# A change to a kernel

A Trainium2 kernel in raw Bass. Each change is traced through the code before it is run; then its result is given, and at the end why.

## The inputs

The reference program's inputs, by name, type and shape:

~~~text
L0_attn_a_x: float32 [8, 512, 256]
L0_attn_a_w_qkv: float32 [768, 256]
L0_attn_a_w_proj: float32 [256, 256]
L0_attn_a_b_proj: float32 [256]
L0_attn_a_rpe_q_table: float32 [16, 16, 63]
L0_attn_a_rpe_k_table: float32 [16, 16, 63]
L0_attn_a_rpe_v_table: float32 [16, 63, 16]
L0_attn_b_wq: float32 [1024, 256]
L0_attn_b_wk: float32 [1024, 256]
L0_attn_b_wv: float32 [1024, 256]
L0_attn_b_wo: float32 [256, 1024]
L0_attn_b_q_gamma: float32 [1024]
L0_attn_b_k_gamma: float32 [1024]
L0_ffn_gate_w: float32 [16, 256]
L0_ffn_Wg: float32 [16, 1024, 256]
L0_ffn_Wu: float32 [16, 1024, 256]
L0_ffn_Wd: float32 [16, 256, 1024]
L0_ffn_Sg: float32 [512, 256]
L0_ffn_Su: float32 [512, 256]
L0_ffn_Sd: float32 [256, 512]
~~~

## The kernel

This version passes the check below. Parts that the changes do not touch are left out, as marked.

~~~python
from contextlib import ExitStack, contextmanager
import numpy as np
import concourse.bass as bass
from concourse import mybir
F32 = mybir.dt.float32
F32R = mybir.dt.float32r
I32 = mybir.dt.int32
ACT = mybir.ActivationFunctionType
ALU = mybir.AluOpType
AX = mybir.AxisListType
ds = bass.ds
P = 128
B, T, C = 8, 512, 256
NT = T // P
KC = C // P
# ... lines 16 to 28 left out
BC = BH * BD
WINDOW = 128
RMS_EPS = 1e-6
B_SCALE = BD ** -0.5
E = 16
CAP = B * T * 2 // E
CT = CAP // P
I_E = 4 * C
I_S = 2 * C
class Chain:
    def __init__(self, engine, sem, start=0):
        self.engine, self.sem, self.start, self.n = engine, sem, start, 0
    def link(self, instruction):
        instruction.then_inc(self.sem, 1)
        self.n += 1
        self.engine.wait_ge(self.sem, self.start + self.n)
    def mark(self, instruction):
        instruction.then_inc(self.sem, 1)
        self.n += 1
    def settle(self):
        self.engine.wait_ge(self.sem, self.start + self.n)
def hold(engine, sem, value, held):
    engine.wait_ge(sem, value)
    engine.sem_inc(held, 1)
class Store:
# ... lines 54 to 56 left out
    def sb(self, name, shape, dt=F32):
        return self.ctx.enter_context(self.nc.sbuf_tensor(f"{self.tag}_{name}", shape, dt))
    def ps(self, name, shape):
        return self.ctx.enter_context(self.nc.psum_tensor(f"{self.tag}_{name}", shape, F32))
    def sem(self, name):
        self.sems.append(self.ctx.enter_context(self.nc.semaphore(f"{self.tag}_{name}")))
        return self.sems[-1]
    @contextmanager
    def programs(self):
        with self.nc.Block() as block:
            yield block
        with self.nc.Block() as ending:
            @ending.gpsimd
            def _(pool):
# ... lines 71 to 79 left out
def norm_stage(nc, tag, ident_d, x_d, xnT_d, attn=None, x1_d=None, xn_d=None, gate=None, scores=None):
    with ExitStack() as ctx:
# ... lines 82 to 93 left out
        x_in = [s.sem(f"x_in{p}") for p in range(2)]
        chain = s.sem("chain")
        held = s.sem("held")
# ... lines 97 to 100 left out
        xT_ready = s.sem("xT_ready")
# ... lines 102 to 134 left out
        def _(sp):
# ... lines 136 to 141 left out
            def load(n, p):
                sp.dma_start(x[:, p, :, :], by_token(x_d, n)).then_inc(x_in[p], 16)
                if attn:
                    sp.dma_start(o[:, p, :, :], by_token(o_d, n)).then_inc(x_in[p], 16)
# ... lines 146 to 186 left out
        def _(pe):
            pe.wait_ge(const_in, 16 * n_const)
            def first(i, p):
# ... lines 190 to 192 left out
                pe.wait_ge(x_in[p], 16 * n_load * i + 16 * n_load)
# ... lines 194 to 205 left out
            def transpose(i, p):
# ... lines 207 to 209 left out
                for k in range(KC):
                    for t in range(NT):
                        last = nc.tensor.transpose(ps_xT[k][:, t * P:(t + 1) * P], xn[:, p, t, k * P:(k + 1) * P], ident[:, :])
                    last.then_inc(xT_ready, 1)
# ... lines 214 to 236 left out
        def _(act):
            act.sem_inc(xnT_ready, KC)
            def first(i, p):
                n = 2 * i + p
                if attn:
                    for k in range(KC):
                        act.wait_ge(oT_ready, KC * n + k + 1)
                        nc.scalar.copy(oT[:, k, :], ps_oT[k][:, :]).then_inc(oT_copied, 1)
            def copy(i, p):
                n = 2 * i + p
                act.wait_ge(xnT_out[p], 16 * i + 16)
                for k in range(KC):
                    act.wait_ge(xT_ready, KC * n + k + 1)
                    nc.scalar.copy(xnT[:, p, k, :], ps_xT[k][:, :]).then_inc(xnT_ready, 1)
# ... lines 251 to 266 left out
        def _(pool):
# ... lines 268 to 273 left out
        def _(dve):
            FIRST = 2 * NT + (3 if attn else 0)
            SECOND = 3 if gate is not None else 0
            if attn:
                dve.sem_inc(y_taken, 1)
                dve.wait_ge(const_in, 16 * n_const)
            if gate is not None:
                dve.sem_inc(shifted, 1)
            def first(i, p, ch, start=False):
                n = 2 * i + p
                dve.wait_ge(x_in[p], 16 * n_load * i + 16 * n_load)
                if attn:
# ... lines 286 to 291 left out
                    dve.sem_inc(y_taken, 1)
# ... lines 293 to 295 left out
                dve.sem_inc(held, 1)
# ... lines 297 to 299 left out
                nc.vector.tensor_scalar(var[:, :, :], mv[:, :, 1:2], LN_EPS, None, ALU.add).then_inc(mv_ready, 1)
# ... lines 301 to 308 left out
            def second(i, p, ch):
# ... lines 310 to 314 left out
                nc.vector.tensor_tensor(sm[:, :, :], ps_l[:, :, :], mx[:, :, :].to_broadcast([P, NT, E]), ALU.subtract).then_inc(shifted, 1)
# ... lines 316 to 320 left out
            def step(i, p):
                ch = Chain(dve, chain, FIRST + (FIRST + SECOND) * (2 * i + p))
                first(i + p, 1 - p, ch)
                second(i, p, ch)
                assert ch.n == FIRST + SECOND
# ... lines 326 to 331 left out
def route_stage(nc, tag, const, scores, st, thr, slot_token, slot_weight):
    with ExitStack() as ctx:
        s = Store(nc, ctx, tag)
        ident = s.sb("ident", [P, P])
        same = s.sb("same", [P, P])
        before = s.sb("before", [P, P])
# ... lines 338 to 345 left out
        parts = s.sb("parts", [P, 2, T])
        partsT = s.sb("partsT", [P, 2, NT, P])
        count = s.sb("count", [P, 1])
# ... lines 349 to 351 left out
        part = s.sb("part", [P, 3, NT * B, E])
# ... lines 353 to 356 left out
        ps_c = s.ps("ps_c", [P, 1])
# ... lines 358 to 360 left out
        chain = s.sem("chain")
        counted = s.sem("counted")
        summed = s.sem("summed")
# ... lines 364 to 371 left out
        def _(sp):
            for tile, dram in ((ident, "ident"), (same, "same"), (before, "before"), (iota, "iota"), (token, "token")):
                sp.dma_start(tile[:, :], const[dram]).then_inc(const_in, 16)
        @block.tensor
        def _(pe):
            pe.wait_ge(const_in, 16 * 5)
            for r in range(3):
                pe.wait_ge(counted, r + 1)
                table = same if r == 0 else before
                nc.tensor.matmul(ps_c[:, :], table[:, :], count[:, :], start=True, stop=True).then_inc(summed, 1)
# ... lines 382 to 399 left out
        def _(dve):
            ch = Chain(dve, chain)
            rounds = [0]
            def total(count_of, op, scalar):
                nc.vector.tensor_scalar(work[:, :], count_of, scalar, None, op, op1=ALU.add, accum_out=count[:, :]).then_inc(counted, 1)
                rounds[0] += 1
                dve.wait_ge(summed, rounds[0])
# ... lines 407 to 415 left out
            ch.link(nc.vector.scalar_tensor_tensor(sel[:, :], st[:, :], thr[:, :], equal[:, :], ALU.is_gt, ALU.add))
            total(sel[:, :], ALU.mult, 1.0)
            ch.link(nc.vector.tensor_copy(offset[:, :], ps_c[:, :]))
            ch.link(nc.vector.tensor_tensor_scan(pos[:, :], ones[:, :], sel[:, :], offset[:, :], ALU.mult, ALU.add))
            ch.link(nc.vector.tensor_tensor(pos[:, :], pos[:, :], sel[:, :], ALU.mult))
            ch.link(nc.vector.tensor_scalar(pos[:, :], pos[:, :], -1.0, None, ALU.add))
# ... lines 422 to 424 left out
            nc.vector.tensor_copy(parts[:, :, :], posi[:, :, :]).then_inc(parts_ready, 1)
# ... lines 426 to 430 left out
            ch.link(nc.vector.tensor_tensor(hit[:, :, :], slot_tile.unsqueeze(2).to_broadcast([P, NT * P, CT]),
                                            iota[:, 0:CT].unsqueeze(1).to_broadcast([P, NT * P, CT]), ALU.is_equal))
            sc = scores[:, :, :, :].rearrange("p t b e -> p (t b e)")
            flat = lambda k: part[:, k, :, :].rearrange("p m e -> p (m e)")
            ch.mark(nc.vector.tensor_copy(part[:, 0, :, :], token[:, :].unsqueeze(2).to_broadcast([P, NT * B, E])))
            ch.link(nc.vector.tensor_single_scalar(flat(1).bitcast(I32), sc.bitcast(I32), HIGH_BITS, ALU.bitwise_and))
            ch.link(nc.vector.tensor_tensor(flat(2), sc, flat(1), ALU.subtract))
            def one_hot(e, q):
                low = partsT[:, 1, :, :].rearrange("p t (b e) -> p (t b) e", e=E)[:, :, ds(e, 1)]
                mine = hit[:, :, :].rearrange("p (m e) c -> p m e c", e=E)[:, :, ds(e, 1), :].rearrange("p m a c -> p m (a c)")
                for k in range(3):
                    nc.vector.tensor_tensor(value[:, q, :, k, :], mine, part[:, k, :, ds(e, 1)].to_broadcast([P, NT * B, CT]), ALU.mult).then_inc(value_ready, 1)
# ... lines 443 to 445 left out
            def take(e, q):
                dve.wait_ge(found_ready, e + 1)
                nc.vector.tensor_copy(found[:, ds(e, 1), :].rearrange("p a s -> p (a s)"), ps_f[q][:, :]).then_inc(taken, 1)
            dve.sem_inc(taken, 2)
            one_hot(0, 0)
            one_hot(1, 1)
            with nc.vector.Fori(0, E // 2 - 1) as i:
# ... lines 453 to 460 left out
            nc.vector.tensor_tensor(slot_weight[:, :, :], slot_weight[:, :, :], ps_s[:, :, 2, :], ALU.add)
BITS = [1 << k for k in range(30, -1, -1)] + [0]
def threshold_dve(nc, dve, ch, n, t, summed, counted):
    st, thr, bits, cand, got, work, count, ps_c = t
    dve.wait_ge(summed, (len(BITS) if n is None else n) + 1)
    ch.link(nc.vector.tensor_scalar(got[:, :], ps_c[:, :], CAP - 0.5, cand[:, :], ALU.is_ge, ALU.mult))
    ch.link(nc.vector.tensor_tensor(thr[:, :], thr[:, :], got[:, :], ALU.max))
    if n is not None:
        ch.link(nc.vector.tensor_tensor(cand[:, :].bitcast(I32), thr[:, :].bitcast(I32), bits[:, ds(n, 1)], ALU.bitwise_or))
        nc.vector.tensor_scalar(work[:, :], st[:, :], cand[:, :], None, ALU.is_ge, op1=ALU.add, accum_out=count[:, :]).then_inc(counted, 1)
def threshold_pe(nc, pe, n, same, count, ps_c, counted, summed):
    pe.wait_ge(counted, n + 1)
    nc.tensor.matmul(ps_c[:, :], same[:, :], count[:, :], start=True, stop=True).then_inc(summed, 1)
def split_piece(nc, ch, masked, x, high, rest):
    ch.link(nc.vector.tensor_single_scalar(masked.bitcast(I32), x.bitcast(I32), HIGH_BITS, ALU.bitwise_and))
# ... lines 476 to 520 stand in the diff
        ident = s.sb("ident", [P, P])
        same = s.sb("same", [P, P])
        bits = s.sb("bits", [P, len(BITS)], I32)
        cand = s.sb("cand", [P, 1])
        got = s.sb("got", [P, 1])
# ... lines 526 to 535 stand in the diff
        table_in = s.sem("table_in")
        st_ready = s.sem("st_ready")
        counted = s.sem("counted")
        summed = s.sem("summed")
        w_in = s.sem("w_in")
# ... lines 541 to 556 stand in the diff
                sp.dma_start(xT[:, p, :, :], by_channel(xnT_d, n)).then_inc(xT_in[p], 16)
                sp.dma_start(x[:, p, :, :], by_token(x_d, n)).then_inc(x_in[p], 16)
            for tile, name in ((ident, "ident"), (same, "same"), (bits, "bits")):
                sp.dma_start(tile[:, :], const[name]).then_inc(table_in, 16)
            sp.dma_start(gT[:, :, :], gT_d).then_inc(w_in, 16)
            sp.dma_start(uT[:, :, :], uT_d).then_inc(w_in, 16)
            load(0, 0)
            load(1, 1)
# ... lines 565 to 571 stand in the diff
                    load(n + 2, p)
            with nc.sync.Fori(0, B // 2 - 1) as i:
                store(i, 0, True)
                store(i, 1, True)
            store(B // 2 - 1, 0, False)
            store(B // 2 - 1, 1, False)
            for p in range(2):
                sp.wait_ge(y_out[p], 16 * (B // 2))
        @block.tensor
        def _(pe):
            pe.wait_ge(table_in, 16 * 3)
# ... lines 583 to 611 stand in the diff
            dve.wait_ge(table_in, 16 * 3)
# ... lines 613 to 711 stand in the diff
                nc.gpsimd.tensor_copy(index[:, q, :], slot_token[:, ds(e, 1), :].rearrange("p a c -> p (a c)")).then_inc(index_ready, 1)
                hold(pool, index_ready, e + 1, held)
                for t in range(CT):
                    nc.gpsimd.indirect_dma_start(xg[:, q, t, :], None, rows_xn, bass.IndirectOffsetOnAxis(index[:, q, t:t + 1], 0),
                                                 bounds_check=B * T - 1).then_inc(gathered[q], 16)
            def step(i, q, more, first=False):
                e = 2 * i + q
                if not first or q:
                    hold(pool, added[1 - q], DONE * (i + q), held)
                if more:
# ... lines 722 to 728 stand in the diff
            step(0, 0, True, first=True)
            step(0, 1, True, first=True)
            with nc.gpsimd.Fori(1, E // 2 - 1) as i:
                step(i, 0, True)
                step(i, 1, True)
            step(E // 2 - 1, 0, True)
            step(E // 2 - 1, 1, False)
            for q in range(2):
                pool.wait_ge(added[q], DONE * (E // 2))
        @block.tensor
# ... lines 739 to 825 stand in the diff
        place = sum(x[0] != "scores" for x in order[:order.index(("scores", k))]) + lag
        out.insert(min(place, len(order) - len(lags)) + k, ("scores", k))
    return out
WINDOW_ORDER = [
    ("out_T", 0), ("scores", 0), ("out_T", 1), ("scores", 1), ("out", 0), ("probs_T", 0), ("probs_T", 1), ("q", 0),
    ("scores", 2), ("q", 1), ("values", 0), ("probs_T", 2), ("values", 1), ("probs_T", 3), ("k", 0),
    ("scores", 3), ("k", 1), ("values", 2), ("probs_T", 4), ("v", 0), ("values", 3), ("q_T", 0), ("probs_T", 5),
# ... lines 833 to 838 left out
def window_stage(nc, tag, const, x_d, xnT_d, wqT_d, wkT_d, wvT_d, woT_d, gamma_d, bias_d, y_d):
    CH = BC // P
    HALVES = 2
    HW = BC // HALVES
    with ExitStack() as ctx:
        s = Store(nc, ctx, tag)
        ident = s.sb("ident", [P, P])
        wT = {kind: [s.sb(f"w{kind}_{part}", [P, KC, BC], F32R) for part in ("high", "rest")] for kind in ("q", "k", "v")}
        woT = s.sb("woT", [P, CH, C])
# ... lines 848 to 850 left out
        xT = s.sb("xT", [P, 2, KC, P])
        xs = [s.sb(f"x_{part}", [P, 2, KC, P], F32R) for part in ("high", "rest")]
        masked = s.sb("masked", [P, HW])
        x = s.sb("x", [P, 2, C])
        raw = s.sb("raw", [P, 2, BC])
# ... lines 856 to 874 left out
        ps_s = [[s.ps(f"ps_s{q}{r}", [P, 2, 2 * P]) for r in range(2)] for q in range(2)]
        ps_p = [s.ps(f"ps_p{q}", [P, 2, 2, P]) for q in range(2)]
        ps_o = s.ps("ps_o", [P, HW])
        ps_w = s.ps("ps_w", [P, HW])
        w_in = {kind: s.sem(f"w_in_{kind}") for kind in ("q", "k", "v")}
        early_in = s.sem("early_in")
        late_in = s.sem("late_in")
        xT_in = [s.sem(f"xT_in{p}") for p in range(2)]
        x_in = [s.sem(f"x_in{p}") for p in range(2)]
        y_out = [s.sem(f"y_out{p}") for p in range(2)]
        chain = s.sem("chain")
        held = s.sem("held")
        half_set = s.sem("half_set")
        w_split = s.sem("w_split")
        x_split = s.sem("x_split")
# ... lines 890 to 907 left out
        def steps(b, t, first, last, order=WINDOW_ORDER):
# ... lines 909 to 927 left out
        def section_number(b, t, kind, k):
            early = isinstance(b, int) and b == 0 and t < 2
# ... lines 930 to 945 left out
        def _(sp):
            def load_xT(b, t):
                sp.dma_start(xT[:, t % 2, :, :], xnT_d[ds(b, 1)].rearrange("a p k t -> p (a k) t")[:, :, t * P:(t + 1) * P]).then_inc(xT_in[t % 2], 16)
# ... lines 949 to 953 left out
            def unit(b, t, first, last):
# ... lines 955 to 962 left out
                sp.dma_start(x[:, t % 2, :], tokens(x_d, b, t)).then_inc(x_in[t % 2], 16)
            load_xT(0, 0)
            for tile, dram, sem in ((w_whole["q"], wqT_d, w_in["q"]), (ident, const["ident"], early_in), (gamma, gamma_d, early_in),
                                    (w_whole["k"], wkT_d, w_in["k"]), (w_whole["v"], wvT_d, w_in["v"]), (bias, bias_d, late_in), (woT, woT_d, late_in)):
                sp.dma_start(tile[tuple(slice(None) for _ in tile.shape)], dram).then_inc(sem, 16)
# ... lines 968 to 974 left out
        def _(pe):
            pe.sem_inc(transposed, 2)
            pe.sem_inc(valued, 2)
            pe.wait_ge(early_in, 16 * 2)
            def section(kind, k, n, b, t):
# ... lines 980 to 982 left out
                if kind in ("q", "k", "v"):
                    if kind == "q" and k == 0:
                        pe.wait_ge(x_split, w + 1)
                    if k == 0:
                        pe.wait_ge(w_split, 1 + ("q", "k", "v").index(kind))
                    terms = [(c, x_part, w_part) for c in range(KC) for x_part, w_part in ((1, 0), (0, 0), (0, 1))]
# ... lines 989 to 991 left out
                elif kind in ("q_T", "k_T"):
                    which = 0 if kind == "q_T" else 1
                    pe.wait_ge(normed_ready, 2 * w + which + 3)
# ... lines 995 to 1049 left out
        def _(act):
            act.sem_inc(exped, 4)
            def section(kind, k, n, b, t):
# ... lines 1053 to 1055 left out
                if kind in ("q", "k"):
                    which = 0 if kind == "q" else 1
                    nc.scalar.activation(square[:, :], ps_w[:, :], ACT.Square, accum_out=ss[:, which, k:k + 1]).then_inc(squared, 1)
                    return
                by_chunk = ps_w[:, :].rearrange("p (c t) -> p c t", t=P)
                if kind == "v":
                    copy = nc.scalar.copy(v[:, t, k * HW:(k + 1) * HW], ps_w[:, :])
                elif kind == "q_T":
                    copy = nc.scalar.copy(qT[:, t % 2, 4 * k:4 * k + 4, :], by_chunk)
                elif kind == "k_T":
                    copy = nc.scalar.copy(kT[:, 4 * k:4 * k + 4, t * P:(t + 1) * P], by_chunk)
                else:
                    copy = nc.scalar.copy(oT[:, 4 * k:4 * k + 4, :], by_chunk)
                copy.then_inc(emptied, 1)
# ... lines 1070 to 1091 left out
        def _(pool):
            nc.gpsimd.memset(minus_half[:, :], -0.5).then_inc(half_set, 1)
            pool.sem_inc(normed_ready, 2)
            pool.wait_ge(half_set, 1)
            with nc.gpsimd.Fori(0, NT * B) as w:
# ... lines 1097 to 1099 left out
                for i in range(2):
                    nc.gpsimd.tensor_scalar(normed[:, i, :], raw[:, i, :], rrms[:, i:i + 1], 1.0, ALU.mult, ALU.mult).then_inc(normed_ready, 1)
        @block.vector
        def _(dve):
            dve.sem_inc(biased, 8)
            dve.sem_inc(copied, 2)
            dve.sem_inc(o_taken, 1)
            LINKS = 6
            def split_x(b, t, ch):
                hold(dve, xT_in[t % 2], 16 * uses(b, t), held)
                flat = lambda x: x[:, t % 2, :, :].rearrange("p k t -> p (k t)")
                split_piece(nc, ch, masked[:, 0:KC * P], flat(xT), *[flat(part) for part in xs])
                dve.sem_inc(x_split, 1)
            def section(kind, k, n, b, t, ch):
                w = NT * b + t
                if kind in ("q", "k"):
                    which = 0 if kind == "q" else 1
                    dve.wait_ge(squared, 4 * w + 2 * which + k + 1)
# ... lines 1118 to 1120 left out
                    nc.vector.tensor_tensor(raw[:, which, half], ps_w[:, :], gamma[:, which, half], ALU.mult).then_inc(emptied, 1)
                    if kind == "k" and k == 1:
                        ch.link(nc.vector.tensor_tensor(ms[:, :], ss[:, :, 0], ss[:, :, 1], ALU.add))
                        nc.vector.tensor_scalar(ms[:, :], ms[:, :], 1.0 / BC, RMS_EPS, ALU.mult, ALU.add).then_inc(ms_ready, 1)
# ... lines 1125 to 1190 left out
def relative_stage(nc, tag, const, xnT_d, wT_d, rows_d, table_d, base_d, bins_d, bins_base_d, vbase_d, scratch, o_d):
    Q, K = 0, 1
    W4 = HG * WIN
    with ExitStack() as ctx:
# ... lines 1195 to 1206 left out
        xT = s.sb("xT", [P, KC, T])
        qk = s.sb("qk", [P, 2, T])
        masked = s.sb("masked", [P, T])
        high = s.sb("high", [P, 2, T], F32R)
        rest = s.sb("rest", [P, 2, T], F32R)
# ... lines 1212 to 1246 left out
        chain = s.sem("chain")
        pool_chain = s.sem("pool_chain")
        held = s.sem("held")
        folded = s.sem("folded")
        set_up = s.sem("set_up")
        xT_in = s.sem("xT_in")
# ... lines 1253 to 1264 left out
        summed = s.sem("summed")
# ... lines 1266 to 1280 left out
        def steps(b, g, first, last, order=RELATIVE_ORDER):
# ... lines 1282 to 1312 left out
        def section_number(b, g, kind, k):
            early = isinstance(b, int) and b == 0 and g < 2
# ... lines 1315 to 1321 left out
        def _(sp):
# ... lines 1323 to 1356 left out
        def _(pe):
# ... lines 1358 to 1460 left out
        def _(act):
# ... lines 1462 to 1534 left out
        def _(pool):
# ... lines 1536 to 1557 left out
        def _(dve):
            SETUP = 3
# ... lines 1560 to 1653 left out
def hybrid_block(nc, ins, out):
    def scratch(name, shape):
        return nc.dram_tensor(name, shape, F32, kind="Internal").ap()
    with ExitStack() as ctx:
# ... lines 1658 to 1668 left out
        def mixture(tag, x, y):
            with nc.sbuf_tensor(f"{tag}_st", [P, T], F32) as st, nc.sbuf_tensor(f"{tag}_thr", [P, 1], F32) as thr:
# ... lines 1671 to 1682 left out
def constants():
# ... lines 1684 to 1707 left out
    masked = (dist > 0) | (dist < -WINDOW)
    b_bias = np.where(masked[:, None], f(-1e9 / B_SCALE), slopes[None, :, None] * dist[:, None].astype(f) / f(B_SCALE))
    same = p[:, None] % E == p[None] % E
# ... lines 1711 to 1733 left out
    last = BUCKETS - 1
# ... lines 1735 to 1789 left out
~~~

## The check

Each version is built for the chip and then run in the instruction-level simulator with its race detector on. The run must end, and the outputs must be finite and agree with the reference within bounds. A version can fail by a data race, a semaphore race, a deadlock, NaN or inf, wrong values, a read of memory that it has not written, or a refusal by the build. The simulator fills memory that was never written with NaN and refuses most reads of bytes that still belong to an earlier tile.

## Change 1, to the kernel above

~~~diff
--- before.py
+++ after.py
@@ -476,45 +476,55 @@
     ch.mark(nc.vector.tensor_copy(high, masked))
     ch.mark(nc.vector.tensor_tensor(rest, x, masked, ALU.subtract))
     ch.settle()
-def hidden_pe(nc, pe, n, hidden, x, g, u, ps_g, ps_u, gu_ready, h_ready, between=lambda j: None):
-    for j in range(hidden):
-        q = j % 2
-        pe.wait_ge(h_ready, hidden * n + j + 1)
-        for ps, w in ((ps_g[q], g), (ps_u[q], u)):
-            terms = [(k, a, b) for k in range(KC) for a, b in ((1, 0), (0, 0), (0, 1))]
-            for k, a, b in terms:
-                last = nc.tensor.matmul(ps[:, :], w[a][:, k, j * P:(j + 1) * P], x[b][:, k, :],
-                                        start=((k, a, b) == terms[0]), stop=((k, a, b) == terms[-1]))
-        last.then_inc(gu_ready, 1)
-        between(j)
-def hidden_act(nc, act, n, hidden, ps_g, gelu, gu_ready, h_ready, gelu_ready):
-    for j in range(hidden):
-        act.wait_ge(gu_ready, hidden * n + j + 1)
-        act.wait_ge(h_ready, hidden * n + j + 1)
-        nc.scalar.activation(gelu[:, j % 2, :], ps_g[j % 2][:, :], ACT.Gelu).then_inc(gelu_ready, 1)
-def hidden_dve(nc, dve, n, hidden, ps_u, gelu, hT, gelu_ready, h_ready, between=lambda j: None):
-    for j in range(hidden):
-        dve.wait_ge(gelu_ready, hidden * n + j + 1)
-        nc.vector.tensor_tensor(hT[:, j, :], gelu[:, j % 2, :], ps_u[j % 2][:, :], ALU.mult).then_inc(h_ready, 1)
-        between(j)
-def down_pe(nc, pe, n, hidden, hT, dT, ps_d, h_ready, d_ready, d_taken):
-    pe.wait_ge(h_ready, hidden * n + hidden + 2)
+def rest_of(nc, rest, x, high):
+    return nc.vector.tensor_tensor(rest, x, high.bitcast(F32), ALU.subtract)
+THREE = ((1, 0), (0, 0), (0, 1))
+RING = 4
+LAG = 2
+def hidden_pe(nc, pe, s, slot, x, g, u, j, ps_g, ps_u, gu_ready, h_ready):
+    q = slot % 2
+    pe.wait_ge(h_ready, s + 1)
+    for ps, w in ((ps_g[q], g), (ps_u[q], u)):
+        terms = [(k, a, b) for k in range(KC) for a, b in THREE]
+        for k, a, b in terms:
+            last = nc.tensor.matmul(ps[:, :], w[a][:, k, j * P:(j + 1) * P], x[b][:, k, :],
+                                    start=((k, a, b) == terms[0]), stop=((k, a, b) == terms[-1]))
+    last.then_inc(gu_ready, 1)
+def down_pe(nc, pe, s, slot, h, d, j, hidden, ps_d, hs_ready, down_done):
+    pe.wait_ge(hs_ready, s + 1)
     for t in range(NT):
-        pe.wait_ge(d_taken, NT * n + t + 1)
-        for j in range(hidden):
-            last = nc.tensor.matmul(ps_d[t % 2][:, :], hT[:, j, t * P:(t + 1) * P], dT[:, j, :], start=(j == 0), stop=(j == hidden - 1))
-        last.then_inc(d_ready, 1)
+        for a, b in THREE:
+            last = nc.tensor.matmul(ps_d[t // 2][:, t % 2, :], h[b][:, slot, t * P:(t + 1) * P], d[a][:, j, :],
+                                    start=(j == 0 and t % 2 == 0 and (a, b) == THREE[0]), stop=(j == hidden - 1 and (a, b) == THREE[-1]),
+                                    skip_group_check=True)
+    last.then_inc(down_done, 1)
+def gelu_act(nc, act, s, slot, ps_g, gelu, gu_ready, h_ready, gelu_ready):
+    act.wait_ge(gu_ready, s + 1)
+    act.wait_ge(h_ready, s + 1)
+    nc.scalar.activation(gelu[:, slot % 2, :], ps_g[slot % 2][:, :], ACT.Gelu).then_inc(gelu_ready, 1)
+def high_act(nc, act, s, slot, raw, h, h_ready, down_done, hh_ready):
+    act.wait_ge(h_ready, s + 3)
+    act.wait_ge(down_done, s + 1)
+    nc.scalar.copy(h[0][:, slot, :], raw[:, slot % 2, :]).then_inc(hh_ready, 1)
+def product_dve(nc, dve, s, slot, ps_u, gelu, raw, gelu_ready, hs_ready, h_ready):
+    dve.wait_ge(gelu_ready, s + 1)
+    dve.wait_ge(hs_ready, s + 1)
+    nc.vector.tensor_tensor(raw[:, slot % 2, :], gelu[:, slot % 2, :], ps_u[slot % 2][:, :], ALU.mult).then_inc(h_ready, 1)
+def rest_dve(nc, dve, s, slot, raw, h, hh_ready, hs_ready):
+    dve.wait_ge(hh_ready, s + 1)
+    rest_of(nc, h[1][:, slot, :], raw[:, slot % 2, :], h[0][:, slot, :]).then_inc(hs_ready, 1)
 def shared_stage(nc, tag, const, scores, st, thr, xnT_d, x_d, gT_d, uT_d, dT_d, y_d):
     HB = I_S // P
-    assert HB * B == len(BITS)
+    PIECES = 2 * KC + HB * C // T
+    assert HB * B == len(BITS) and HB == RING
     with ExitStack() as ctx:
         s = Store(nc, ctx, tag)
         gT = s.sb("gT", [P, KC, I_S])
         uT = s.sb("uT", [P, KC, I_S])
         dT = s.sb("dT", [P, HB, C])
-        masked = s.sb("masked", [P, T])
         g = [s.sb(f"g_{part}", [P, KC, I_S], F32R) for part in ("high", "rest")]
         u = [s.sb(f"u_{part}", [P, KC, I_S], F32R) for part in ("high", "rest")]
+        d = [s.sb(f"d_{part}", [P, HB, C], F32R) for part in ("high", "rest")]
         xT = s.sb("xT", [P, 2, KC, T])
         xs = [s.sb(f"x_{part}", [P, 2, KC, T], F32R) for part in ("high", "rest")]
         x = s.sb("x", [P, 2, NT, C])
@@ -526,10 +536,11 @@
         work = s.sb("work", [P, T])
         count = s.sb("count", [P, 1])
         gelu = s.sb("gelu", [P, 2, T])
-        hT = s.sb("hT", [P, 2, HB, T])
+        raw = s.sb("raw", [P, 2, T])
+        h = [s.sb(f"h_{part}", [P, RING, T], F32R) for part in ("high", "rest")]
         ps_g = [s.ps(f"ps_g{q}", [P, T]) for q in range(2)]
         ps_u = [s.ps(f"ps_u{q}", [P, T]) for q in range(2)]
-        ps_d = [s.ps(f"ps_d{q}", [P, C]) for q in range(2)]
+        ps_d = [s.ps(f"ps_d{q}", [P, 2, C]) for q in range(2)]
         ps_t = s.ps("ps_t", [P, T])
         ps_c = s.ps("ps_c", [P, 1])
         search = (st, thr, bits, cand, got, work, count, ps_c)
@@ -541,16 +552,25 @@
         xT_in = [s.sem(f"xT_in{p}") for p in range(2)]
         x_in = [s.sem(f"x_in{p}") for p in range(2)]
         chain = s.sem("chain")
-        held = s.sem("held")
+        w_high = s.sem("w_high")
         w_split = s.sem("w_split")
+        x_high = s.sem("x_high")
         x_split = s.sem("x_split")
         gu_ready = s.sem("gu_ready")
         gelu_ready = s.sem("gelu_ready")
         h_ready = s.sem("h_ready")
-        d_ready = s.sem("d_ready")
+        hh_ready = s.sem("hh_ready")
+        hs_ready = s.sem("hs_ready")
+        down_done = s.sem("down_done")
         d_taken = s.sem("d_taken")
         y_out = [s.sem(f"y_out{p}") for p in range(2)]
         block = ctx.enter_context(s.programs())
+        def weight_pieces():
+            for w, parts in ((gT, g), (uT, u)):
+                for k in range(KC):
+                    yield w[:, k, :], parts[0][:, k, :], parts[1][:, k, :]
+            for j in range(0, HB, 2):
+                yield [w[:, j:j + 2, :].rearrange("p j c -> p (j c)") for w in (dT, *d)]
         @block.sync
         def _(sp):
             def load(n, p):
@@ -565,7 +585,7 @@
             sp.dma_start(dT[:, :, :], dT_d).then_inc(w_in, 16)
             def store(i, p, more):
                 n = 2 * i + p
-                sp.wait_ge(d_taken, NT * n + NT + 2)
+                sp.wait_ge(d_taken, NT * n + NT)
                 sp.dma_start(by_token(y_d, n), x[:, p, :, :]).then_inc(y_out[p], 16)
                 if more:
                     sp.wait_ge(y_out[p], 16 * i + 16)
@@ -583,29 +603,60 @@
             for t in range(NT):
                 last = nc.tensor.transpose(ps_t[:, t * P:(t + 1) * P], scores[:, t, :, :].rearrange("p b e -> p (b e)"), ident[:, :])
             last.then_inc(st_ready, 1)
-            pe.wait_ge(w_in, 16 * 3)
-            pe.wait_ge(w_split, 1)
-            with nc.tensor.Fori(0, B // 2) as i:
-                for p in range(2):
-                    pe.wait_ge(x_split, 2 * i + p + 1)
-                    hidden_pe(nc, pe, 2 * i + p, HB, [x_[:, p, :, :] for x_ in xs], g, u, ps_g, ps_u, gu_ready, h_ready,
-                              lambda j: threshold_pe(nc, pe, HB * (2 * i + p) + j, same, count, ps_c, counted, summed))
-                    down_pe(nc, pe, 2 * i + p, HB, hT[:, p, :, :], dT, ps_d, h_ready, d_ready, d_taken)
+            pe.wait_ge(w_split, PIECES)
+            def down(step, j):
+                if j == 0:
+                    pe.wait_ge(d_taken, step)
+                down_pe(nc, pe, step, j, h, d, j, HB, ps_d, hs_ready, down_done)
+            def batch(i, p, first):
+                n = 2 * i + p
+                pe.wait_ge(x_split, KC * n + KC)
+                for j in range(HB):
+                    step = HB * n + j
+                    hidden_pe(nc, pe, step, j, [part[:, p, :, :] for part in xs], g, u, j, ps_g, ps_u, gu_ready, h_ready)
+                    threshold_pe(nc, pe, step, same, count, ps_c, counted, summed)
+                    if not first or j >= LAG:
+                        down(step - LAG, (j - LAG) % HB)
+            batch(0, 0, True)
+            batch(0, 1, False)
+            with nc.tensor.Fori(1, B // 2) as i:
+                batch(i, 0, False)
+                batch(i, 1, False)
+            for j in range(HB - LAG, HB):
+                down(HB * (B - 1) + j, j)
             threshold_pe(nc, pe, len(BITS), same, count, ps_c, counted, summed)
         @block.scalar
         def _(act):
-            with nc.scalar.Fori(0, B) as n:
-                hidden_act(nc, act, n, HB, ps_g, gelu, gu_ready, h_ready, gelu_ready)
+            act.sem_inc(down_done, RING)
+            def split_x(i, p):
+                act.wait_ge(xT_in[p], 16 * i + 16)
+                for k in range(KC):
+                    nc.scalar.copy(xs[0][:, p, k, :], xT[:, p, k, :]).then_inc(x_high, 1)
+            act.wait_ge(w_in, 16 * 3)
+            for w, high, _ in weight_pieces():
+                nc.scalar.copy(high, w).then_inc(w_high, 1)
+            split_x(0, 0)
+            def batch(i, p, more):
+                for j in range(HB):
+                    step = HB * (2 * i + p) + j
+                    gelu_act(nc, act, step, j, ps_g, gelu, gu_ready, h_ready, gelu_ready)
+                    if more and j == 0:
+                        split_x(i + p, 1 - p)
+                    high_act(nc, act, step, j, raw, h, h_ready, down_done, hh_ready)
+            with nc.scalar.Fori(0, B // 2 - 1) as i:
+                batch(i, 0, True)
+                batch(i, 1, True)
+            batch(B // 2 - 1, 0, True)
+            batch(B // 2 - 1, 1, False)
         @block.vector
         def _(dve):
             dve.sem_inc(h_ready, 2)
-            dve.sem_inc(d_taken, 2)
-            LINKS = 3 * KC + 3 * HB
-            def split_x(ch, i, p):
-                hold(dve, xT_in[p], 16 * i + 16, held)
+            dve.sem_inc(hs_ready, 2)
+            LINKS = 3 * HB
+            def split_x(n, p):
+                dve.wait_ge(x_high, KC * n + KC)
                 for k in range(KC):
-                    split_piece(nc, ch, masked[:, :], xT[:, p, k, :], *[part[:, p, k, :] for part in xs])
-                dve.sem_inc(x_split, 1)
+                    rest_of(nc, xs[1][:, p, k, :], xT[:, p, k, :], xs[0][:, p, k, :]).then_inc(x_split, 1)
             ch = Chain(dve, chain)
             ch.mark(nc.vector.memset(thr[:, :], 0.0))
             ch.mark(nc.vector.memset(cand[:, :], 0.0))
@@ -613,99 +664,103 @@
             dve.wait_ge(st_ready, 1)
             ch.link(nc.vector.tensor_copy(st[:, :], ps_t[:, :]))
             nc.vector.tensor_scalar(work[:, :], st[:, :], cand[:, :], None, ALU.is_ge, op1=ALU.add, accum_out=count[:, :]).then_inc(counted, 1)
-            dve.wait_ge(w_in, 16 * 3)
-            for w, parts in ((gT, g), (uT, u)):
-                for k in range(KC):
-                    split_piece(nc, ch, masked[:, :], w[:, k, :], *[part[:, k, :] for part in parts])
-            dve.sem_inc(w_split, 1)
+            for m, (w, high, rest) in enumerate(weight_pieces()):
+                dve.wait_ge(w_high, m + 1)
+                rest_of(nc, rest, w, high).then_inc(w_split, 1)
             SETUP = ch.n
-            split_x(ch, 0, 0)
-            def step(i, p, more):
+            split_x(0, 0)
+            def finish(n, p, i):
+                dve.wait_ge(x_in[p], 16 * i + 16)
+                dve.wait_ge(down_done, RING + HB * n + HB)
+                for t in range(NT):
+                    nc.vector.tensor_tensor(x[:, p, t, :], x[:, p, t, :], ps_d[t // 2][:, t % 2, :], ALU.add).then_inc(d_taken, 1)
+            def batch(i, p, first=False, more=True):
                 n = 2 * i + p
-                ch = Chain(dve, chain, LINKS * n + SETUP + 3 * KC)
-                hidden_dve(nc, dve, n, HB, ps_u, gelu, hT[:, p, :, :], gelu_ready, h_ready,
-                           lambda j: threshold_dve(nc, dve, ch, HB * n + j, search, summed, counted))
-                if more:
-                    split_x(ch, i + p, 1 - p)
-                dve.wait_ge(x_in[p], 16 * i + 16)
-                for t in range(NT):
-                    dve.wait_ge(d_ready, NT * n + t + 1)
-                    nc.vector.tensor_tensor(x[:, p, t, :], x[:, p, t, :], ps_d[t % 2][:, :], ALU.add).then_inc(d_taken, 1)
-            with nc.vector.Fori(0, B // 2 - 1) as i:
-                step(i, 0, True)
-                step(i, 1, True)
-            step(B // 2 - 1, 0, True)
-            step(B // 2 - 1, 1, False)
+                ch = Chain(dve, chain, LINKS * n + SETUP)
+                for j in range(HB):
+                    step = HB * n + j
+                    product_dve(nc, dve, step, j, ps_u, gelu, raw, gelu_ready, hs_ready, h_ready)
+                    threshold_dve(nc, dve, ch, step, search, summed, counted)
+                    rest_dve(nc, dve, step, j, raw, h, hh_ready, hs_ready)
+                    if more and j == 0:
+                        split_x(n + 1, 1 - p)
+                    if j == LAG - 1 and not first:
+                        finish(n - 1, 1 - p, i + p - 1)
+            batch(0, 0, first=True)
+            batch(0, 1)
+            with nc.vector.Fori(1, B // 2 - 1) as i:
+                batch(i, 0)
+                batch(i, 1)
+            batch(B // 2 - 1, 0)
+            batch(B // 2 - 1, 1, more=False)
+            finish(B - 1, 1, B // 2 - 1)
             threshold_dve(nc, dve, Chain(dve, chain, LINKS * B + SETUP), None, search, summed, counted)
 def expert_stage(nc, tag, ident_d, xn_d, slot_token, slot_weight, gT_d, uT_d, dT_d, y_d):
     HB = I_E // P
     DONE = 16 * CT
+    PIECES = [(m, k, i) for m in (0, 1) for k in range(KC) for i in range(0, I_E, T)] + [(2, 0, i) for i in range(0, HB * C, T)]
+    UP = 2 * KC * I_E // T
+    EACH = len(PIECES)
     rows_xn = xn_d.rearrange("b t c -> (b t) c")
     rows_y = y_d.rearrange("b t c -> (b t) c")
     with ExitStack() as ctx:
         s = Store(nc, ctx, tag)
         ident = s.sb("ident", [P, P])
-        gT = s.sb("gT", [P, 2, KC, I_E])
-        uT = s.sb("uT", [P, 2, KC, I_E])
-        dT = s.sb("dT", [P, 2, HB, C])
-        masked = s.sb("masked", [P, T])
+        whole = [s.sb("gT", [P, KC, I_E]), s.sb("uT", [P, KC, I_E]), s.sb("dT", [P, 1, HB * C])]
         g = [s.sb(f"g_{part}", [P, 2, KC, I_E], F32R) for part in ("high", "rest")]
         u = [s.sb(f"u_{part}", [P, 2, KC, I_E], F32R) for part in ("high", "rest")]
+        d = [s.sb(f"d_{part}", [P, 2, 1, HB * C], F32R) for part in ("high", "rest")]
         index = s.sb("index", [P, 2, CT], I32)
         xg = s.sb("xg", [P, 2, CT, C])
-        xT = s.sb("xT", [P, 2, KC, T])
         xs = [s.sb(f"x_{part}", [P, 2, KC, T], F32R) for part in ("high", "rest")]
         gelu = s.sb("gelu", [P, 2, T])
-        hT = s.sb("hT", [P, HB, T])
+        raw = s.sb("raw", [P, 2, T])
+        h = [s.sb(f"h_{part}", [P, RING, T], F32R) for part in ("high", "rest")]
         eo = s.sb("eo", [P, 2, CT, C])
         ps_x = [s.ps(f"ps_x{k}", [P, T]) for k in range(KC)]
         ps_g = [s.ps(f"ps_g{q}", [P, T]) for q in range(2)]
         ps_u = [s.ps(f"ps_u{q}", [P, T]) for q in range(2)]
-        ps_d = [s.ps(f"ps_d{q}", [P, C]) for q in range(2)]
+        ps_d = [s.ps(f"ps_d{q}", [P, 2, C]) for q in range(2)]
         ident_in = s.sem("ident_in")
-        up_in = [s.sem(f"up_in{q}") for q in range(2)]
-        down_in = [s.sem(f"down_in{q}") for q in range(2)]
+        w_in = [s.sem(f"{m}_in") for m in "gud"]
         held = s.sem("held")
-        chain = s.sem("chain")
+        w_high = s.sem("w_high")
         w_split = s.sem("w_split")
+        x_high = s.sem("x_high")
         x_split = s.sem("x_split")
         index_ready = s.sem("index_ready")
         gathered = [s.sem(f"gathered{q}") for q in range(2)]
         x_T = s.sem("x_T")
-        xT_ready = s.sem("xT_ready")
         gu_ready = s.sem("gu_ready")
         gelu_ready = s.sem("gelu_ready")
         h_ready = s.sem("h_ready")
-        d_ready = s.sem("d_ready")
+        hh_ready = s.sem("hh_ready")
+        hs_ready = s.sem("hs_ready")
+        down_done = s.sem("down_done")
         d_taken = s.sem("d_taken")
         added = [s.sem(f"added{q}") for q in range(2)]
         block = ctx.enter_context(s.programs())
+        X_STEP = 5
+        def piece(q, m):
+            which, k, i = PIECES[m]
+            parts = (g, u, d)[which]
+            return whole[which][:, k, i:i + T], parts[0][:, q, k, i:i + T], parts[1][:, q, k, i:i + T]
+        def pieces_at(j):
+            return range(2 * j, min(2 * j + 2, EACH))
         @block.sync
         def _(sp):
             sp.dma_start(ident[:, :], ident_d).then_inc(ident_in, 16)
-            def load_up(e, q):
-                sp.dma_start(gT[:, q, :, :], gT_d[ds(e, 1)].rearrange("a p k i -> p (a k) i")).then_inc(up_in[q], 16)
-                sp.dma_start(uT[:, q, :, :], uT_d[ds(e, 1)].rearrange("a p k i -> p (a k) i")).then_inc(up_in[q], 16)
-            def load_down(e, q):
-                sp.dma_start(dT[:, q, :, :], dT_d[ds(e, 1)].rearrange("a p k i -> p (a k) i")).then_inc(down_in[q], 16)
-            def step(i, q, up=True):
-                e = 2 * i + q
-                if up:
-                    sp.wait_ge(w_split, e + 2)
-                    load_up(e + 3, 1 - q)
-                sp.wait_ge(d_ready, CT * e + CT)
-                load_down(e + 2, q)
-            load_up(0, 0)
-            load_up(1, 1)
-            load_down(0, 0)
-            load_down(1, 1)
-            sp.wait_ge(w_split, 1)
-            load_up(2, 0)
-            with nc.sync.Fori(0, E // 2 - 2) as i:
-                step(i, 0)
-                step(i, 1)
-            step(E // 2 - 2, 0)
-            step(E // 2 - 2, 1, up=False)
+            def load(e, m):
+                dram = (gT_d, uT_d, dT_d)[m]
+                sp.dma_start(whole[m][:, :, :].rearrange("p k i -> p (k i)"), dram[ds(e, 1)].rearrange("a p k i -> p (a k i)")).then_inc(w_in[m], 16)
+            def next_loads(e):
+                for m, last in enumerate((UP // 2, UP, EACH)):
+                    sp.wait_ge(w_split, EACH * e + last)
+                    load(e + 1, m)
+            for m in range(3):
+                load(0, m)
+            with nc.sync.Fori(0, E - 1) as e:
+                next_loads(e)
         @block.gpsimd
         def _(pool):
             def gather(e, q):
@@ -722,7 +777,7 @@
                     hold(pool, x_T, KC * e + KC, held)
                     gather(e + 1, 1 - q)
                 for t in range(CT):
-                    hold(pool, d_taken, CT * e + t + 3, held)
+                    hold(pool, d_taken, CT * e + t + 1, held)
                     nc.gpsimd.indirect_dma_start(rows_y, bass.IndirectOffsetOnAxis(index[:, q, t:t + 1], 0), eo[:, q, t, :], None,
                                                  bounds_check=B * T - 1, compute_op=ALU.add).then_inc(added[q], 16)
             gather(0, 0)
@@ -739,87 +794,127 @@
         def _(pe):
             def transpose_rows(i, q, e):
                 pe.wait_ge(gathered[q], DONE * i + DONE)
+                pe.wait_ge(x_split, KC * e + KC)
                 for k in range(KC):
                     for t in range(CT):
                         last = nc.tensor.transpose(ps_x[k][:, t * P:(t + 1) * P], xg[:, q, t, k * P:(k + 1) * P], ident[:, :])
                     last.then_inc(x_T, 1)
-            def step(i, q, more):
+            def down(e, q, j, step):
+                if j == 0:
+                    pe.wait_ge(w_split, EACH * e + EACH)
+                    pe.wait_ge(d_taken, CT * e)
+                by_block = [part[:, q, :, :].rearrange("p a (j c) -> p (a j) c", c=C) for part in d]
+                down_pe(nc, pe, step, j % RING, h, by_block, j, HB, ps_d, hs_ready, down_done)
+            def expert(i, q, first=False, more=True):
                 e = 2 * i + q
-                pe.wait_ge(w_split, e + 1)
-                pe.wait_ge(x_split, e + 1)
-                hidden_pe(nc, pe, e, HB, *[[part[:, q, :, :] for part in parts] for parts in (xs, g, u)], ps_g, ps_u, gu_ready, h_ready)
-                if more:
-                    transpose_rows(i + q, 1 - q, e + 1)
-                pe.wait_ge(down_in[q], 16 * i + 16)
-                down_pe(nc, pe, e, HB, hT, dT[:, q, :, :], ps_d, h_ready, d_ready, d_taken)
+                pe.wait_ge(w_split, EACH * e + UP)
+                pe.wait_ge(x_split, KC * e + 2 * KC)
+                for j in range(HB):
+                    step = HB * e + j
+                    hidden_pe(nc, pe, step, j, *[[part[:, q, :, :] for part in parts] for parts in (xs, g, u)], j, ps_g, ps_u, gu_ready, h_ready)
+                    if j >= LAG:
+                        down(e, q, j - LAG, step - LAG)
+                    elif not first:
+                        down(e - 1, 1 - q, HB + j - LAG, step - LAG)
+                    if more and j == X_STEP:
+                        transpose_rows(i + q, 1 - q, e + 1)
             pe.sem_inc(x_T, KC)
+            pe.sem_inc(x_split, KC)
             pe.wait_ge(ident_in, 16)
             transpose_rows(0, 0, 0)
-            with nc.tensor.Fori(0, E // 2 - 1) as i:
-                step(i, 0, True)
-                step(i, 1, True)
-            step(E // 2 - 1, 0, True)
-            step(E // 2 - 1, 1, False)
+            expert(0, 0, first=True)
+            expert(0, 1)
+            with nc.tensor.Fori(1, E // 2 - 1) as i:
+                expert(i, 0)
+                expert(i, 1)
+            expert(E // 2 - 1, 0)
+            expert(E // 2 - 1, 1, more=False)
+            for j in range(HB - LAG, HB):
+                down(E - 1, 1, j, HB * (E - 1) + j)
         @block.scalar
         def _(act):
-            def copy_rows(e, q):
+            act.sem_inc(down_done, RING)
+            def split_w(e, q, m):
+                which = PIECES[m][0]
+                if m in (0, UP // 2, UP):
+                    act.wait_ge(w_in[which], 16 * e + 16)
+                w, high, _ = piece(q, m)
+                nc.scalar.copy(high, w).then_inc(w_high, 1)
+            def split_x(e, q):
                 for k in range(KC):
                     act.wait_ge(x_T, KC * e + k + 1 + KC)
-                    nc.scalar.copy(xT[:, q, k, :], ps_x[k][:, :]).then_inc(xT_ready, 1)
-            def step(i, q, more):
-                hidden_act(nc, act, 2 * i + q, HB, ps_g, gelu, gu_ready, h_ready, gelu_ready)
-                if more:
-                    copy_rows(2 * i + q + 1, 1 - q)
-            copy_rows(0, 0)
+                    nc.scalar.copy(xs[0][:, q, k, :], ps_x[k][:, :]).then_inc(x_high, 1)
+            def expert(i, q, more=True):
+                e = 2 * i + q
+                for j in range(HB):
+                    step = HB * e + j
+                    gelu_act(nc, act, step, j, ps_g, gelu, gu_ready, h_ready, gelu_ready)
+                    mine = pieces_at(j) if more else ()
+                    for m in mine[:1]:
+                        if m == UP:
+                            act.wait_ge(down_done, RING + HB * e)
+                        split_w(e + 1, 1 - q, m)
+                    high_act(nc, act, step, j % RING, raw, h, h_ready, down_done, hh_ready)
+                    for m in mine[1:]:
+                        split_w(e + 1, 1 - q, m)
+                    if more and j == X_STEP + 1:
+                        split_x(e + 1, 1 - q)
+            for m in range(EACH):
+                split_w(0, 0, m)
+            split_x(0, 0)
             with nc.scalar.Fori(0, E // 2 - 1) as i:
-                step(i, 0, True)
-                step(i, 1, True)
-            step(E // 2 - 1, 0, True)
-            step(E // 2 - 1, 1, False)
+                expert(i, 0)
+                expert(i, 1)
+            expert(E // 2 - 1, 0)
+            expert(E // 2 - 1, 1, more=False)
         @block.vector
         def _(dve):
             dve.sem_inc(h_ready, 2)
-            dve.sem_inc(d_taken, 2)
-            PIECES = [(w, parts, k, slice(i, i + T)) for w, parts in ((gT, g), (uT, u)) for k in range(KC) for i in range(0, I_E, T)]
-            LINKS = 3 * (len(PIECES) + KC)
-            def split_w(ch, i, q, j):
-                if j >= len(PIECES):
-                    return
-                if j == 0:
-                    hold(dve, up_in[q], 32 * i + 32, held)
-                w, parts, k, columns = PIECES[j]
-                split_piece(nc, ch, masked[:, :], w[:, q, k, columns], *[part[:, q, k, columns] for part in parts])
-                if j == len(PIECES) - 1:
-                    dve.sem_inc(w_split, 1)
-            def split_x(ch, e, q):
-                hold(dve, xT_ready, KC * e + KC, held)
+            dve.sem_inc(hs_ready, 2)
+            def split_w(e, q, m):
+                w, high, rest = piece(q, m)
+                dve.wait_ge(w_high, EACH * e + m + 1)
+                rest_of(nc, rest, w, high).then_inc(w_split, 1)
+            def split_x(e, q):
                 for k in range(KC):
-                    split_piece(nc, ch, masked[:, :], xT[:, q, k, :], *[part[:, q, k, :] for part in xs])
-                dve.sem_inc(x_split, 1)
-            def step(i, q, first=False, more=True):
-                e = 2 * i + q
-                ch = Chain(dve, chain, LINKS * e + LINKS)
-                hidden_dve(nc, dve, e, HB, ps_u, gelu, hT, gelu_ready, h_ready, (lambda j: split_w(ch, i + q, 1 - q, j)) if more else (lambda j: None))
-                if more:
-                    split_x(ch, e + 1, 1 - q)
-                if not first:
+                    dve.wait_ge(x_high, KC * e + k + 1)
+                    rest_of(nc, xs[1][:, q, k, :], ps_x[k][:, :], xs[0][:, q, k, :]).then_inc(x_split, 1)
+            def finish(e, q, i, early):
+                if not early:
                     dve.wait_ge(added[q], DONE * i)
+                dve.wait_ge(down_done, RING + HB * e + HB)
                 for t in range(CT):
-                    dve.wait_ge(d_ready, CT * e + t + 1)
-                    nc.vector.tensor_tensor(eo[:, q, t, :], ps_d[t % 2][:, :],
+                    nc.vector.tensor_tensor(eo[:, q, t, :], ps_d[t // 2][:, t % 2, :],
                                             slot_weight[:, ds(e, 1), t:t + 1].rearrange("p a c -> p (a c)").to_broadcast([P, C]),
                                             ALU.mult).then_inc(d_taken, 1)
-            ch = Chain(dve, chain)
-            for j in range(len(PIECES)):
-                split_w(ch, 0, 0, j)
-            split_x(ch, 0, 0)
-            step(0, 0, first=True)
-            step(0, 1, first=True)
-            with nc.vector.Fori(1, E // 2 - 1) as i:
-                step(i, 0)
-                step(i, 1)
-            step(E // 2 - 1, 0)
-            step(E // 2 - 1, 1, more=False)
+            def expert(i, q, first=False, more=True, early=False):
+                e = 2 * i + q
+                for j in range(HB):
+                    step = HB * e + j
+                    mine = pieces_at(j) if more else ()
+                    product_dve(nc, dve, step, j, ps_u, gelu, raw, gelu_ready, hs_ready, h_ready)
+                    for m in mine[:1]:
+                        split_w(e + 1, 1 - q, m)
+                    rest_dve(nc, dve, step, j % RING, raw, h, hh_ready, hs_ready)
+                    for m in mine[1:]:
+                        split_w(e + 1, 1 - q, m)
+                    if more and j == X_STEP + 1:
+                        split_x(e + 1, 1 - q)
+                    if j == LAG - 1 and not first:
+                        finish(e - 1, 1 - q, i + q - 1, early)
+            for m in range(EACH):
+                split_w(0, 0, m)
+            split_x(0, 0)
+            expert(0, 0, first=True)
+            expert(0, 1, early=True)
+            expert(1, 0, early=True)
+            expert(1, 1)
+            with nc.vector.Fori(2, E // 2 - 1) as i:
+                expert(i, 0)
+                expert(i, 1)
+            expert(E // 2 - 1, 0)
+            expert(E // 2 - 1, 1, more=False)
+            finish(E - 1, 1, E // 2 - 1, False)
 def scores_later(order, lags):
     out = [x for x in order if x[0] != "scores"]
     for k, lag in enumerate(lags):
~~~

### Trace

1. The hunks in order.
 - Helpers: `rest_of`, `THREE`, `RING = 4` and `LAG = 2` are added. `hidden_pe` becomes per step. `down_pe` takes three F32R terms and waits on `hs_ready`. `high_act`, `product_dve` and `rest_dve` use `raw` (2 slots) and `h` (4 slots).
 - Shared tiles: `masked` and `hT` go. `d`, `raw` and `h` arrive, and `ps_d` becomes two [P, 2, C] tiles.
 - Shared semaphores: `w_high`, `x_high`, `hh_ready`, `hs_ready` and `down_done` are new. `held` and `d_ready` go.
 - Shared store: the wait becomes `NT * n + NT`.
 - Shared PE, ACT and DVE: down projections trail by two steps, ACT makes the high parts, and DVE makes the rests.
 - Expert: single-buffered `whole` weights, 12 pieces per expert, double-buffered split weights, the same `h` ring, new `finish` points.
 - Pool: the wait becomes `CT * e + t + 1`.

2. Constants and space. HB is 512/128 = 4 in shared and 1024/128 = 8 in expert. NT = 4, and CAP = 8*512*2/16 = 512, so CT = 4. `ps_d` holds 2*256*4 = 2048 bytes per tile, exactly one bank. Shared banks: 2+2+2+1+1 = 8. Expert banks: 2+2+2+2 = 8. Expert SBUF is 24 KiB of `whole`, 96 of `g`, `u` and `d`, 8 of `xg`, 16 of `xs`, 4+4 of `gelu` and `raw`, 16 of `h`, and 8 of `eo`: about 176 KiB, far enough under the 208 KiB usable.

3. Do two groups in one `ps_d` bank clobber each other? `start` is true only for `j == 0 and t % 2 == 0` and the first term. At j = 0, t = 0 clears the bank's bits and writes columns 0..255. At t = 1 no start is given, the bits of columns 256..511 are clear, and the write overwrites. From j = 1 on, all terms add. The Trainium skill's PSUM page names this idiom (`first_mm` only on the first matmul in the bank, disjoint columns). Closed.

4. Is `ps_d` reused before DVE empties it? Shared: at j = 0, `pe.wait_ge(d_taken, step)` with step = 4n. Each finish adds NT = 4, so batches 0..n-1 are taken. Expert: `CT * e` likewise. DVE waits `down_done >= RING + HB*n + HB`, and `act.sem_inc(down_done, RING)` supplies the 4. Closed.

5. Does the shared pipeline block? DVE in batch n at j = 1 runs `finish(n - 1, ...)`, needing the down of step 4n-1. PE at j = 1 issues `down(step - LAG)` = 4n+1-2 = 4n-1, after `threshold_pe(4n+1)`, which waits `counted >= 4n+2`. That is met by the initial increment plus `threshold_dve(4n)`. PE's j = 2 down (step 4n) waits `d_taken >= 4n`, given by that finish. The final `threshold_pe(32)` waits 33 counts, and the 33rd comes from `threshold_dve(31)`. No cycle.

6. Weight pieces. Shared: 4 pieces of 512 columns from `gT` and `uT`, and 2 from `dT`, so `PIECES` = 4 + 1024/512 = 6. Expert: 8 + 4 = 12, UP = 8. `w_split` is awaited at 12e+4, 12e+8 and 12e+12 before each single-buffered reload. Each rest waited for its high copy, so both reads of `whole` are done. Writing `g[1-q]` comes after `gelu_act` of step 8e, which waits for the first hidden group of expert e, later in PE order than all hidden groups of e-1. Writing `d[1-q]` first waits `down_done >= RING + HB * e`. Closed.

7. Transposes: `transpose_rows` waits `x_split >= 2e+2`, and `pe.sem_inc(x_split, KC)` gives 2, so both rests of expert e-1 have left `ps_x`. The hidden group waits 2e+4, the rests of e. Closed. In `finish`, the first waited reuse is e = 2, q = 0 with `added[0] >= DONE*1`. Closed.

8. Ring counters. `product_dve(s)` overwrites `raw[s%2]`, so rest s-2 must be done. DVE starts with `dve.sem_inc(hs_ready, 2)`, and after rest s-2 the value is 2 + (s-1) = s+1, which is the wait. `high_act(s)` waits `h_ready >= s+3` = 2 + (s+1), product s done, and `down_done >= s+1` = 4 + (s-3), down s-4 done. Both fit their initial values.

9. `down_pe(s)` has `pe.wait_ge(hs_ready, s + 1)`. It reads `h[0]` and `h[1]` in the slot of step s. Rest s brings `hs_ready` to 2 + (s+1) = s+3. Is the offset of 2 missing? At s = 0 the wait asks for 1, met by the initial 2 with no rest written. At s = 2 it asks for 3, which is rest 0. So this wait by itself covers only rest s-2.

10. Does something else order it in shared? Down s is normally issued after `threshold_pe(s+2)`, which waits `counted >= s+3`. That value comes from `threshold_dve(s+1)`, which follows `rest_dve(s)` on the same strict FIFO VectorE queue. The steady shared loop is therefore plausibly covered by DVE order. The tail is not. After `batch(i, 1, ...)` of the last batch, PE has passed `threshold_pe(31)`, `counted >= 32`, which is `threshold_dve(30)`. That precedes `rest_dve(30)` in DVE order. `down(30)` then waits `hs_ready >= 31`, which is rest 28, and `down(31)` waits 32, rest 29. Nothing orders PE's reads of slots 2 and 3 behind rests 30 and 31. For steps 30 and 31 even `high_act` is unordered, since no PE wait before those downs covers it.

11. Expert has no threshold between. Before down s, `hidden_pe(s+2)` waits `h_ready >= s+3`, product s. The high copy by ACT and the rest by DVE follow product s, and PE waits for neither. For s = 2: `hs_ready >= 3` is rest 0, `h_ready >= 5` is product 2, and `high_act(2)` and `rest_dve(2)` may still be writing `h[..][:, 2, :]`. The j == 0 waits on `w_split` and `d_taken` concern other data. The same gap occurs in the middle (s = 60) and at the tail. An early read could also meet never-written bytes in the first four slots or old data later, but the unordered pair exists whatever the timing.

12. Weighing. Banks, space, piece counts and start flags hold, and no cycle was found. The one fault is `down_pe`'s wait, short by the two initial increments. It is first met at the tail of the shared stage and again throughout the expert stage: PE reads of `h` against ACT and DVE writes of the same bytes with nothing ordering them. Stale values would be a consequence, but at the shared tail, where the slots hold old data of `h`, the race detector meets the unordered accesses first. The forecast is a data race.

Verdict before the run: it fails with a data race (chance of passing: 4 in 100).

### Result

The version deadlocked.

~~~text
DeadlockException: Deadlock detected!
simulate(): machine quiescent with 14 timeline(s) still parked — deadlock:
  Core 0: DVE waits for ACT, ACT waits for SP, SP waits for DVE.
  The program has branches, so an instruction said to be still to come may never run.
  Core 0: DVE is stuck at I-12078 (TensorTensor, kernel.py:480): fs_hh_ready (Sem198) is 4 and must be >= 5. ACT I-11856 (TensorCopy, kernel.py:508) adds 1 on each pass of its loop, and ACT is stuck in that loop at I-11899; 15 more instructions would add to it.
  Core 0: ACT is stuck at I-11899 (TensorCopy, kernel.py:634): fs_xT_in0 (Sem186) is 16 and must be >= 32. SP I-11278 (DMACopy, kernel.py:577) would add 16, but comes 4 instructions after I-27192, where SP is stuck.
  Core 0: SP is stuck at I-27192 (FusedRegOps, just before ke
~~~

## Trying a fix

The stage is `shared_stage` (`fs_`). DVE waits `hh_ready` 5, which only `high_act(4)` gives. In batch 1 ACT reaches `split_x(1, 0)` first, at `j == 0`, and waits `xT_in0` 32: the load of batch 2. SP issues it after `store(0, 0, True)`, whose `d_taken` wait of 4 needs `finish(0, ...)`. DVE runs that only at `j == LAG - 1`, after `rest_dve(4)`. The cut message hides SP's semaphore. The changed placement of the splits and of `finish` closes this cycle, and DVE's own split at `j == 0` closes it too. Both splits must follow `finish`, so `j == LAG` suits; the expert split already comes late. Separately, steps 9 to 11 hold: `down_pe` omits `hs_ready`'s initial 2 and needs `s + 3`.

~~~diff
--- before.py
+++ after.py
@@ -492,5 +492,5 @@
     last.then_inc(gu_ready, 1)
 def down_pe(nc, pe, s, slot, h, d, j, hidden, ps_d, hs_ready, down_done):
-    pe.wait_ge(hs_ready, s + 1)
+    pe.wait_ge(hs_ready, s + 3)
     for t in range(NT):
         for a, b in THREE:
@@ -641,5 +641,5 @@
                     step = HB * (2 * i + p) + j
                     gelu_act(nc, act, step, j, ps_g, gelu, gu_ready, h_ready, gelu_ready)
-                    if more and j == 0:
+                    if more and j == LAG:
                         split_x(i + p, 1 - p)
                     high_act(nc, act, step, j, raw, h, h_ready, down_done, hh_ready)
@@ -683,5 +683,5 @@
                     threshold_dve(nc, dve, ch, step, search, summed, counted)
                     rest_dve(nc, dve, step, j, raw, h, hh_ready, hs_ready)
-                    if more and j == 0:
+                    if more and j == LAG:
                         split_x(n + 1, 1 - p)
                     if j == LAG - 1 and not first:
~~~

At `j == 2` ACT has given both high copies that DVE needs before `finish(n - 1, ...)`, so SP can load before either split needs the data. `down_pe` now waits for rest s, whose high copy needs only down s-4, issued earlier by PE; no new cycle appears. Tile sizes and increment totals stay the same. The remaining risk is a fault in the expert stage that the deadlock hid, or one resting on a left-out Pool line. Chance of passing: 87 in 100.

The patched version passed the check.

The run confirms the two changes only together; `s + 3` was not tested alone, and nothing ran on a chip. They cure both faults and give up two steps of lead for the next batch's split. "Both splits must follow `finish`" holds only while `load` stays whole: `xT` could load earlier, after `x_split`. The forecast's "needs only down s-4" omits `act.wait_ge(h_ready, s + 3)`, product s.

## Why change 1 failed

Each queue runs in order, and each of the three waits had its supplier behind another of them; the code's program waits give the rule. Before the change, DVE alone split x, and `step` made batch n - 1's additions inside its own step, before the split of batch n + 1, so no high copy of batch n stood between them and the load.

The second fault is the one of steps 9 to 11: a wait on a counter that starts at 2 must add that 2 to the rests it asks for. The old `down_pe` did so with `hidden * n + hidden + 2`.

A chip would hang too: the waits are program waits, and the Trainium skill's page on debugging hangs lists unsatisfiable semaphore waits as a cause.

The trace in hindsight. Step 5 went wrong. It closed with "No cycle" after following only PE and DVE through `counted` and `d_taken`. It never followed `act.wait_ge(xT_in[p], 16 * i + 16)` to SP's `load(n + 2, p)`. The hunks showing `finish(n - 1, 1 - p, i + p - 1)` after `rest_dve`, and ACT's `split_x` before `high_act`, with the printed `store` and its `load(n + 2, p)`, were enough.

Step 12's ranking fails with it. The gap of steps 9 to 11 is a real flaw in the code, and the patched version does not have it. By step 10's own account the shared loop is covered by `counted` until the tail, so the stall at step 4 comes before the first exposed read. No run showed the race itself.

Step 11, which the try accepts whole, overstates the gap in the expert stage, and so does step 12's "throughout". From expert 1 on, the `d_taken` wait at `j == 0` asks for `finish(e - 1, ...)`, which follows rest 8e + 1 on DVE, so downs 8e and 8e + 1 are ordered. The `x_split` wait at the start of `expert` likewise covers rest 8e - 2. The other downs stay exposed, step 11's examples s = 2 and s = 60 among them.

To carry over. When a pipeline change delays the step that frees a buffer or advances the step that consumes the next load, follow the DMA queue's waits as part of the cycle check, and check every tile bundled into that load separately.
